# A change to a kernel

A Trainium2 kernel in raw Bass. Each change is traced through the code before it is run; then its result is given, and at the end why.

## The inputs

From the reference program:

~~~python
kernel_name = 'mk_seq_postln_d1_jaxref_r8_4fed11'
~~~

The reference program's inputs, by name, type and shape:

~~~text
L0_attn_x: float32 [4, 512, 256]
L0_attn_W_in: float32 [256, 512]
L0_attn_conv_w: float32 [256, 256, 4]
L0_attn_conv_b: float32 [256]
L0_attn_W_x: float32 [256, 160]
L0_attn_W_dt: float32 [128, 256]
L0_attn_b_dt: float32 [256]
L0_attn_A_log: float32 [256, 16]
L0_attn_D: float32 [256]
L0_attn_W_out: float32 [256, 256]
L0_ffn_w_router: float32 [256]
L0_ffn_wq: float32 [256, 2048]
L0_ffn_bq: float32 [2048]
L0_ffn_wk: float32 [256, 1024]
L0_ffn_bk: float32 [1024]
L0_ffn_wv: float32 [256, 1024]
L0_ffn_bv: float32 [1024]
L0_ffn_wo: float32 [2048, 256]
L0_ffn_w_gate: float32 [256, 1024]
L0_ffn_w_up: float32 [256, 1024]
L0_ffn_w_down: float32 [1024, 256]
L0_ffn_ln1_w: float32 [256]
L0_ffn_ln2_w: float32 [256]
~~~

## The kernel

This version passes the check below. Parts that the changes do not touch are left out, as marked.

~~~python
from contextlib import ExitStack
import numpy as np
import concourse.bass as bass
from concourse import mybir
F32 = mybir.dt.float32
BF16 = mybir.dt.bfloat16
ALU = mybir.AluOpType
ACT = mybir.ActivationFunctionType
AX = mybir.AxisListType
P = 128
HEAD_DIM = 128
N_HEADS = 16
# ... lines 13 to 22 left out
NEG = -1.0e38
FRONT_AT = {
    -24: ("xT0", "xT1"), -23: ("cv0a",), -22: ("cv0b",), -21: ("cv0c",), -20: ("cv0d",), -19: ("cv1a",),
    -18: ("cv1b",), -17: ("cv1c",), -16: ("cv1d",), -13: ("su", "r0", "r1"), -12: ("dt",), -11: ("bc",),
# ... lines 27 to 36 stand in the diff
    14: ("pf",), 15: ("ga", "cs"),
}
NORM_AT = {5: "hs", 6: "hp", 7: "hr", 8: "ht"}
LAST_TAIL = (
# ... lines 41 to 44 left out
NO_FILL = (
    "su", "s1", "s2", "s3", "s4", "s5", "s6", "rs", "y0", "y1", "g0", "g1", "ls0", "ls1",
# ... lines 47 to 50 left out
        self.at = {}
        self.uses = [0] * 8
    def add(self, name, bank):
        self.at[name] = (bank, self.uses[bank])
        self.uses[bank] += 1
# ... lines 56 to 59 left out
def block_kernel(nc, x, W_in, conv_w, conv_b, W_x, W_dt, b_dt, A_log, D, W_out, w_router, wq, bq, wk, bk, wv, bv,
                 wo, w_gate, w_up, w_down, ln1_w, ln2_w, inv_freq, out):
    B, L, DM = x.shape
    DIN, NST = A_log.shape
# ... lines 64 to 66 left out
    C = L // P
    KD = DM // P
    K = max(1, int(L * CAPACITY))
    S = B * K
    ST = S // P
    PAD = TAPS - 1
    NCOL = DM + 1
    HQK = N_HEADS + N_KV
    FC = FF // P
    assert DIN == DM and C == 4 and KD == 2 and DTR == P and K == 64 and ST == 2
    fills = Fills()
    rest = [0]
    held = [None]
    def add_rest(name):
# ... lines 81 to 83 left out
        fills.add(name, bank_no)
        rest[0] += 1
        return bank_no
    def add_pieces(b, pieces):
        for piece in pieces:
            if piece == "cs" and b % 2 == 0:
                continue
            if piece[:2] == "cv":
                if piece[-1] == "a":
                    held[0] = add_rest((piece[:3], b))
                elif piece[-1] == "d":
                    held[0] = None
            elif piece not in NO_FILL:
                add_rest((piece, b))
# ... lines 98 to 100 left out
    add_rest("vec")
    for i in range(4):
        add_rest(("vc", i))
    NPAIR = NST // 2
    T_LAST = B * NST - 1
    NU = 2 * B * NST
    def tails(t):
# ... lines 108 to 124 stand in the diff
        if norms(t) == "ht":
            add_rest(("h1T", 0))
    for piece in LAST_TAIL:
        if piece[0] == "q":
            fills.add(("qk", 0, int(piece[1:])), int(piece[1:]) % 4)
        elif piece[0] == "v":
            fills.add(("v", int(piece[1:])), 4 + int(piece[1:]))
        else:
            add_pieces(B - 1, (piece,))
    fills.add(("h1T", 1), 4)
    for j in range(HQK // 2):
        fills.add(("qk", 1, j), j % 4)
    for p in range(ST):
        fills.add(("selT", p), 4 + p)
    for v in range(2, 4):
        fills.add(("v", v), 6 + v % 2)
    for i in range(N_HEADS + LAG_MIX):
        if i < N_HEADS:
            fills.add(("sc", i), i % 3)
        if 0 <= i - LAG_TURN < N_HEADS:
            fills.add(("pT", i - LAG_TURN), 3 + (i - LAG_TURN) % 2)
        if 0 <= i - LAG_MIX < N_HEADS:
            fills.add(("o", i - LAG_MIX), 5)
    for p in range(ST):
        fills.add(("wo", p), 6 + p)
    fills.add(("h2T", 0), 0)
    PUTS = B * C // 2 // ST
    put_banks = ((5, 0, 6, 7), (1, 2, 3, 4))
    for p in range(ST):
        for f in range(FC):
            if (p, f) == (0, FC - 1):
                fills.add(("h2T", 1), 0)
            fills.add(("gu", p, f), 1 + f % 4)
        fills.add(("dn", p), 6 + p)
        for i in range(PUTS):
            fills.add(("put", PUTS * p + i), put_banks[p][i])
    with ExitStack() as ctx:
        def sb(name, shape, dt=F32):
            return ctx.enter_context(nc.sbuf_tensor(name, shape, dt))
        def sem(name):
            return ctx.enter_context(nc.semaphore(name))
        bank = [ctx.enter_context(nc.psum_tensor(f"bank{i}", [P, 512], F32)) for i in range(8)]
        filled = [sem(f"filled{i}") for i in range(8)]
        drained = [sem(f"drained{i}") for i in range(8)]
        def at(name):
            return bank[fills.at[name][0]]
        def wait_free(pe, name):
            i, k = fills.at[name]
            if k:
                pe.wait_ge(drained[i], k)
        def fill_done(name, ins):
            ins.then_inc(filled[fills.at[name][0]], 1)
        def wait_filled(eng, name):
            i, k = fills.at[name]
            eng.wait_ge(filled[i], k + 1)
        def drain_done(name, ins):
            ins.then_inc(drained[fills.at[name][0]], 1)
        def wait_drained(eng, name):
            i, k = fills.at[name]
            eng.wait_ge(drained[i], k + 1)
# ... lines 185 to 187 left out
        before = sb("before", [P, P])
        earlier = sb("earlier", [P, P], BF16)
# ... lines 190 to 207 left out
        front_a, (conv_t, w_in_s, w_inT, spare) = parts("front_a", [(TAPS, KD, DIN), (KD, 2 * DIN), (KD, DM), (KD, DM)])
        conv_x = conv_raw[:].rearrange("p a b -> p (a b)").rearrange("p (t k o) -> p t k o", t=TAPS, k=KD)
        front_b, (pre, sp_e, delta, xsT) = parts("front_b", [(KD, L)] * 4)
        front_c, (xT, sp_w) = parts("front_c", [(KD, PAD + L), (KD, L)])
        w_x_s = sb("w_x_s", [P, KD, DTR + 2 * NST])
        w_dt_s = sb("w_dt_s", [P, DIN])
        w_out_s = sb("w_out_s", [P, KD, DM])
        NVEC = 5 * KD + N_HEADS + 2 * N_KV
        vec_rows = sb("vec_rows", [NVEC, P])
        vec = sb("vec", [P, NVEC])
        CB, BDT, DSK, LN1, LN2 = (i * KD for i in range(5))
# ... lines 219 to 221 left out
        a_exp = sb("a_exp", [P, 2 * KD, NST])
        a_neg = sb("a_neg", [P, 2 * KD, NPAIR])
        router = sb("router", [P, DM])
# ... lines 225 to 227 left out
        copies = [parts(f"copy{i}", [(KD, L)] * 3 + [(C, DM), (KD, L), (C, DM)]) for i in range(2)]
        silu_r, uT, resT, du_rows = ([copies[i][1][j] for i in range(2)] for j in range(4))
        duT, x_rows = copies[0][1][4:]
        dtT = sb("dtT", [P, L])
        bcT = sb("bcT", [2 * NST, L])
        c_stage = nc.dram_tensor("c_stage", [B, NST, L], F32, kind="Internal").ap()
        b_rows = sb("b_rows", [P, 2, C, NST])
        fold = sb("fold", [P, P // 2])
        NDA, NBU, NH, NZ, NCW = 4, 4, 6, 2, 4
        BU_BANK, Y_BANK = (0, 2, 3, 1), (4, 5)
        loop_buf = sb("loop_buf", [P, NZ * 2 * C * DM + 2 * 2 * KD * L])
        zed = loop_buf[:, 0:NZ * 2 * C * DM].rearrange("p (s c k n d) -> p s c k n d", s=NZ, c=C, k=2 * KD, n=2)
        delta_wide = loop_buf[:, NZ * 2 * C * DM:].rearrange("p (s i l) -> p s i l", s=2, i=2 * KD)
# ... lines 241 to 251 left out
        z = sb("z", [P, C, DM])
# ... lines 253 to 259 left out
        h_buf = sb("h", [P, ST * DM + KD * S])
        change_buf = sb("change", [P, ST * DM])
# ... lines 262 to 273 left out
        bias = sb("bias", [P, N_HEADS, 2])
# ... lines 275 to 279 left out
        w_o = front_b[:, 0:N_HEADS * DM].rearrange("p (h n) -> p h n", h=N_HEADS)
# ... lines 281 to 291 left out
        x_att = state_buf[:, 0:ST * DM].rearrange("p (t d) -> p t d", t=ST)
        gate_s = state_buf[:, ST * DM:ST * DM + 2 * S].rearrange("p (a s) -> p a s", a=2)
        total = loop_buf[:, FC * S:FC * S + B * C * DM].rearrange("p (b c d) -> p b c d", b=B, c=C)
# ... lines 295 to 297 left out
        h_rows = h_buf[:, 0:ST * DM].rearrange("p (t d) -> p t d", t=ST)
        hT = h_buf[:, ST * DM:].rearrange("p (k s) -> p k s", k=KD)
        in_x = [sem(f"in_x{i}") for i in range(2)]
        in_w = {n: sem(f"in_{n}") for n in ("w_in", "conv0", "conv1", "vec", "w_x", "w_dt", "w_out", "a", "router", "freq",
# ... lines 302 to 313 left out
        sp_exp = sem("sp_exp")
        sp_one = sem("sp_one")
        sp_log = sem("sp_log")
# ... lines 317 to 320 left out
        delta_ready = sem("delta_ready")
        z_act = sem("z_act")
        z_dve = sem("z_dve")
        z_pool = sem("z_pool")
        bu_filled = sem("bu_filled")
# ... lines 326 to 332 stand in the diff
        g_ready = sem("g_ready")
        var_ready = sem("var_ready")
        rstd_ready = sem("rstd_ready")
        rows_ready = sem("rows_ready")
# ... lines 337 to 364 left out
        def _(sp):
            def load_x(b):
                if b >= 1:
                    wait_filled(sp, ("xT1", b - 1))
                sp.dma_start(x_rows, x[b].rearrange("(c p) d -> p c d", p=P)).then_inc(in_x[b % 2], 16)
            def load(name, dst, src):
                sp.dma_start(dst, src).then_inc(in_w[name], 16)
# ... lines 372 to 376 left out
            for v, n in ((conv_b, KD), (b_dt, KD), (D, KD), (ln1_w, KD), (ln2_w, KD), (bq, N_HEADS), (bk, N_KV), (bv, N_KV)):
                load("vec", vec_rows[row:row + n, :], v.rearrange("(r p) -> r p", p=P))
                row += n
            load("w_x", w_x_s[:], W_x.rearrange("(k p) n -> p k n", p=P))
            load("w_dt", w_dt_s[:], W_dt)
            for i in range(2):
                load("a", a_exp[i * P // 2:(i + 1) * P // 2, :, :], A_log.rearrange("(k p) n -> p k n", p=P // 2))
            load("freq", freq[:], inv_freq.rearrange("(o n) -> o n", o=1).partition_broadcast(P))
# ... lines 385 to 404 stand in the diff
                if g >= NCW:
                    sp.wait_ge(weighed, 2 * (g - NCW + 1))
# ... lines 407 to 425 stand in the diff
            load("w_v", w_v, wv.rearrange("(k p) n -> p k n", p=P))
            widen_c(B * NPAIR - 3)
            load("w_o", w_o, wo.rearrange("(h p) n -> p h n", p=P))
            widen_c(B * NPAIR - 2)
            load("w_dn", w_dn, w_down.rearrange("(f p) n -> p f n", p=P))
            widen_c(B * NPAIR - 1)
            wait_drained(sp, ("o1", B - 2))
            load("w_qk", w_qk[:, :, 0:N_HEADS * HEAD_DIM], wq.rearrange("(k p) n -> p k n", p=P))
            load("w_qk", w_qk[:, :, N_HEADS * HEAD_DIM:], wk.rearrange("(k p) n -> p k n", p=P))
            sp.wait_ge(scanned, NU)
            sp.wait_ge(weighed, B * NST)
            load("w_gu", w_gu[:, :, 0:FF], w_gate.rearrange("(k p) n -> p k n", p=P))
            load("w_gu", w_gu[:, :, FF:], w_up.rearrange("(k p) n -> p k n", p=P))
            for b in range(B):
                sp.wait_ge(out_ready, b + 1)
                if b < B - 1:
                    sp.dma_start(out[b].rearrange("(c p) d -> p c d", p=P), out_rows[:, b]).then_inc(stored, 16)
            for i in range(2):
                if i == 1:
                    sp.wait_ge(last_ready, 1)
                rows = out[B - 1, 2 * i * P:2 * (i + 1) * P].rearrange("(c p) d -> p c d", p=P)
                sp.dma_start(rows, out_rows[:, B - 1, 2 * i:2 * i + 2]).then_inc(stored, 16)
            sp.wait_ge(stored, 16 * (B + 1))
        @block.tensor
        def _(pe):
# ... lines 451 to 453 left out
            def convolve(b, o, quarter):
                name = (f"cv{o}", b)
                if quarter == 0:
                    wait_free(pe, name)
                    wait_drained(pe, ("xT0", b))
                    wait_drained(pe, ("xT1", b))
# ... lines 460 to 468 left out
            def front(b, piece):
                o = int(piece[-1]) if piece[-1].isdigit() else 0
                name = (piece, b)
                if piece in NO_FILL:
                    return
                if piece[:2] == "cv":
                    return convolve(b, int(piece[2]), "abcd".index(piece[3]))
                wait_free(pe, name)
                t = at(name)
                if piece in ("xT0", "xT1"):
                    pe.wait_ge(in_x[b % 2], 16 * (b // 2 + 1))
                    for c in range(C):
                        mm = turn(t[:, c * P:(c + 1) * P], x_rows[:, c, o * P:(o + 1) * P])
                elif piece in ("r0", "r1"):
                    wait_drained(pe, ("xT0", b))
                    wait_drained(pe, ("xT1", b))
                    for k in range(KD):
                        mm = pe.matmul(t[:], w_in_s[:, k, DIN + o * P:DIN + (o + 1) * P], xT[:, k, PAD:],
                                       start=(k == 0), stop=(k == KD - 1))
                elif piece == "dt":
                    pe.wait_ge(in_w["w_x"], 16)
                    pe.wait_ge(u_ready, b + 1)
                    for k in range(KD):
                        mm = pe.matmul(t[:], w_x_s[:, k, 0:DTR], uT[b % 2][:, k, :], start=(k == 0), stop=(k == KD - 1))
                elif piece == "bc":
                    for k in range(KD):
                        mm = pe.matmul(t[0:2 * NST, :], w_x_s[:, k, DTR:DTR + 2 * NST], uT[b % 2][:, k, :],
                                       start=(k == 0), stop=(k == KD - 1))
                elif piece == "cr":
                    wait_drained(pe, ("bc", b))
                    for c in range(C):
                        mm = pe.transpose(t[:, c * 2 * NST:(c + 1) * 2 * NST], bcT[:, c * P:(c + 1) * P],
                                          ident[0:2 * NST, 0:2 * NST])
                elif piece in ("du0", "du1"):
                    pe.wait_ge(du_ready, KD * (b + 1))
                    for i in range(2):
                        c = 2 * o + i
                        for k in range(KD):
                            a = i * DM + k * P
                            mm = turn(t[:, a:a + P], duT[:, k, c * P:(c + 1) * P])
                elif piece in ("dl0", "dl1"):
                    pe.wait_ge(in_w["w_dt"], 16)
                    wait_drained(pe, ("dt", b))
                    mm = pe.matmul(t[:], w_dt_s[:, o * P:(o + 1) * P], dtT[:], start=True, stop=True)
                fill_done(name, mm)
            def tail(b, piece):
# ... lines 515 to 520 left out
                if piece in ("o0", "o1"):
# ... lines 522 to 524 left out
                    for i in range(2):
                        cols = slice((2 * o + i) * P, (2 * o + i + 1) * P)
                        for k in range(KD):
                            mm = pe.matmul(t[:, i * DM:(i + 1) * DM], gT[:, k, cols], w_out_s[:, k, :],
                                           start=(k == 0), stop=(k == KD - 1))
                        for k in range(KD):
                            a = i * DM + k * P
                            mm = pe.matmul(t[:, a:a + P], resT[b % 2][:, k, cols], ident[:], start=False,
                                           stop=True, skip_group_check=True)
                elif piece == "sb":
                    for c in range(C):
                        pe.wait_ge(x1_ready, 2 * b + c // 2 + 1)
                        mm = pe.matmul(t[:, c * P:(c + 1) * P], x1[:, C * b + c, DM:DM + 1].to_broadcast([P, P]), ident[:],
# ... lines 538 to 554 left out
                            mm = pe.matmul(t[:, i * P:(i + 1) * P], tab[:, c, :], onehot[:, b // 2, c, :],
                                           start=(c == 0), stop=(c == C - 1))
                fill_done(name, mm)
            def turn_bu(u):
                g, k = u // 4, u % 4
                if u >= NBU:
                    pe.wait_ge(scanned, u - NBU + 1)
                for c in range(C):
                    if k == 0:
                        if g == 0 and c >= C // 2:
                            pe.wait_ge(z_dve, 2 * (c - C // 2 + 1))
                        elif c == C - 1:
                            pe.wait_ge(z_pool, g)
                        else:
                            pe.wait_ge(z_act, z_count(g, c))
                    mm = turn(bank[BU_BANK[u % NBU]][:, c * P:(c + 1) * P],
                              zed[:, g % NZ, c, k].rearrange("p n d -> p (n d)"))
                mm.then_inc(bu_filled, 1)
            def add_states(t):
                b, m, h = t // NST, t % NST // 2, t % 2
# ... lines 575 to 577 left out
                for j in range(2):
                    mm = pe.matmul(bank[Y_BANK[h]][j * P // 2:(j + 1) * P // 2, :], fold[:], state[t % NH][:, j, :],
                                   start=(m == 0), stop=(m == NPAIR - 1))
# ... lines 581 to 622 left out
            for i in range(KD):
                for j in range(KD):
                    a = i * DM + j * P
                    mm = turn(at("wT")[:, a:a + P], w_in_s[:, j, i * P:(i + 1) * P])
            fill_done("wT", mm)
            wait_free(pe, "vec")
            pe.wait_ge(in_w["vec"], 16 * 8)
            fill_done("vec", pe.transpose(at("vec")[:, 0:NVEC], vec_rows[:], ident[0:NVEC, 0:NVEC]))
# ... lines 631 to 636 left out
                for i in range(KD):
                    mm = pe.matmul(at(("vc", v))[:].rearrange("p (t o) -> p t o", t=2), w_inT[:, i, j * P:(j + 1) * P],
                                   conv_t[:, k:k + 2, i, :], start=(i == 0), stop=(i == KD - 1))
                fill_done(("vc", v), mm)
# ... lines 641 to 653 stand in the diff
                if t >= LAG_ADD:
                    add_states(t - LAG_ADD)
                for b, piece in tails(t):
                    tail(b, piece)
                if 2 * t + 3 < NU:
                    turn_bu(2 * t + 3)
                for b, piece in fronts(t):
                    front(b, piece)
# ... lines 662 to 712 left out
            def project(h, p):
# ... lines 714 to 716 left out
                mm = pe.matmul(at(("wo", p))[:, 0:DM], oT[:, h, p * P:(p + 1) * P], w_o[:, h, :],
# ... lines 718 to 742 left out
            def down(p):
                wait_free(pe, ("dn", p))
                for f in range(FC):
                    pe.wait_ge(m_ready, p * FC + f + 1)
                    mm = pe.matmul(at(("dn", p))[:, 0:DM], mT[:, f, p * P:(p + 1) * P], w_dn[:, f, :],
                                   start=(f == 0), stop=(f == FC - 1))
                fill_done(("dn", p), mm)
            def put_back(i):
# ... lines 751 to 756 left out
                for j in range(2):
                    c = (2 * i + j) % C
                    mm = pe.matmul(at(name)[:, j * DM:(j + 1) * DM], selT[r:r + K, p, c * P:(c + 1) * P],
# ... lines 760 to 773 left out
        def _(act):
            seq = [0]
            def link(ins):
                seq[0] += 1
                ins.then_inc(act_seq, 1)
                act.wait_ge(act_seq, seq[0])
# ... lines 780 to 784 left out
            def front(b, piece):
                o = int(piece[-1]) if piece[-1].isdigit() else 0
                name = (piece, b)
                if piece in ("xT0", "xT1"):
# ... lines 789 to 791 left out
                elif piece in ("r0", "r1"):
# ... lines 793 to 800 left out
                elif piece in ("cv0d", "cv1d"):
                    o = int(piece[2])
                    if b == 0 and o == 0:
                        wait_drained(act, "vec")
                    if b >= 1:
                        act.wait_ge(res_ready, b)
                    copy_out((piece[:3], b), xsT[:, o, :], func=ACT.Identity, bias=vec[:, CB + o:CB + o + 1])
# ... lines 808 to 810 left out
                elif piece == "su":
# ... lines 812 to 817 left out
                    elif b == 1:
                        wait_drained(act, ("r1", 0))
# ... lines 820 to 822 left out
                elif piece == "bc":
                    if b >= 1:
                        wait_filled(act, ("cr", b - 1))
                        act.wait_ge(c_staged, 16 * b)
                    copy_out(name, bcT[:], at(name)[0:2 * NST, :])
                elif piece == "cr":
                    copy_out(name, b_rows[:, b % 2], at(name)[:, 0:C * 2 * NST].rearrange("p (c n) -> p c n", c=C)[:, :, 0:NST])
                elif piece in ("du0", "du1"):
                    copy_out(name, flat(du_rows[b % 2][:, 2 * o:2 * o + 2, :]))
# ... lines 832 to 856 stand in the diff
                    act.activation(delta, sp_w, ACT.Ln).then_inc(sp_log, KD)
            def rope_tables():
                half = HEAD_DIM // 2
                act.wait_ge(angles, 1)
                ang = z[:, 0:2, :].rearrange("p a b -> p (a b)").rearrange("p (c f) -> p c f", c=C)
                for tab, f0, sign in ((cos_tab, 0, 1.0), (sin_tab, half, -1.0)):
                    act.activation(tab[:, :, 0:half], ang[:, :, f0:f0 + half], ACT.Sin, scale=sign).then_inc(tables, 1)
                    act.activation(tab[:, :, half:], ang[:, :, f0:f0 + half], ACT.Sin).then_inc(tables, 1)
            def tail(b, piece):
# ... lines 866 to 872 left out
                elif piece in ("la0", "la1"):
# ... lines 874 to 876 left out
                    for c in range(2 * o, 2 * o + 2):
                        ins = act.activation(x1[:, C * b + c, 0:DM], z[:, c, :], ACT.Identity, scale=rstd[:, 0, c:c + 1],
                                             bias=shift[:, 0, c:c + 1])
# ... lines 880 to 884 left out
                elif piece == "cs" and b % 2 == 1:
                    wait_filled(act, name)
                    act.activation(cosT[:, (b // 2) * P:(b // 2 + 1) * P], at(name)[:, 0:P], ACT.Copy)
                    drain_done(name, act.activation(sinT[:, (b // 2) * P:(b // 2 + 1) * P], at(name)[:, P:2 * P], ACT.Copy))
            def make_z(g, c):
                b, m = g // NPAIR, g % NPAIR
                if c == 0:
                    for i in range(2):
                        wait_drained(act, (f"du{i}", b))
                    wait_drained(act, ("cr", b))
                    if g >= NZ:
                        act.wait_ge(bu_filled, 4 * (g - NZ + 1))
                for i in range(2):
                    n = 2 * m + i
                    act.activation(zed[:, g % NZ, c, :, i, :], du_rows[b % 2][:, c, :].rearrange("p (k d) -> p k d", k=2 * KD), ACT.Copy,
# ... lines 900 to 907 stand in the diff
                               scale=a_neg[:, k, m:m + 1]).then_inc(decay_made, 1)
            def rows_to_T(name, w):
                p = name[1]
                wait_filled(act, name)
                for k in range(KD):
                    last = act.activation(hT[:, k, p * P:(p + 1) * P], at(name)[:, k * P:(k + 1) * P], ACT.Copy,
                                          scale=vec[:, w + k:w + k + 1])
                drain_done(name, last)
            def exchange(p, j):
# ... lines 917 to 919 left out
                if i0 == 0:
                    act.wait_ge(summed, B * NST)
# ... lines 922 to 927 left out
            def copy_v(v):
                if v == 0:
                    wait_filled(act, ("du1", B - 1))
# ... lines 931 to 940 left out
            copy_out("vec", vec[:], at("vec")[:, 0:NVEC])
            wait_drained(act, "vec")
            act.activation(bias_swap[0:HEAD_DIM // 2, :], vec[HEAD_DIM // 2:, BQ:BQ + HQK], ACT.Copy)
            act.activation(bias_swap[HEAD_DIM // 2:, :], vec[0:HEAD_DIM // 2, BQ:BQ + HQK], ACT.Copy).then_inc(bias_swapped, 1)
            act.wait_ge(in_w["a"], 32)
            link(act.activation(a_exp[:], a_exp[:], ACT.Exp))
            for i in range(2):
                half = slice(i * P // 2, (i + 1) * P // 2)
                act.activation(a_neg[half], a_exp[half].rearrange("p k (m n) -> p k m n", n=2)[:, :, :, i], ACT.Copy,
                               scale=-1.0).then_inc(a_ready, 1)
            for v in range(4):
# ... lines 952 to 960 stand in the diff
            make_z(0, 0)
            make_z(0, 1)
# ... lines 963 to 969 stand in the diff
                if t % 2 == 0 and t < T_LAST - 1:
                    for c in range(C - 1):
                        make_z(t // 2 + 1, c)
                for b, piece in tails(t):
                    tail(b, piece)
                for b, piece in fronts(t):
                    front(b, piece)
# ... lines 977 to 992 left out
            scale = float(HEAD_DIM) ** -0.5
            for i in range(N_HEADS + LAG_MIX):
                if i < N_HEADS:
# ... lines 996 to 1000 left out
                    act.activation(probs[:, h % 3, 0:P], at(("sc", h))[:, 0:P], ACT.Exp, bias=bias[:, h, 0:1],
                                   scale=scale, accum_out=sums[:, h, 0:1])
                    drain_done(("sc", h), act.activation(probs[:, h % 3, P:], at(("sc", h))[:, P:P + S], ACT.Exp,
                                                         bias=bias[:, h, 1:2], scale=scale, accum_out=sums[:, h, 1:2]))
                if i >= LAG_MIX:
                    h = i - LAG_MIX
                    w = BV + h // (N_HEADS // N_KV)
                    copy_out(("o", h), oT[:, h, :], at(("o", h))[:, 0:S], func=ACT.Identity, bias=vec[:, w:w + 1])
            act.activation(gate[:, :, 0:1], sel[:, :, DM:DM + 1], ACT.Exp, scale=-1.0).then_inc(gate_exp, 1)
# ... lines 1010 to 1019 left out
            for b in range(B):
                act.wait_ge(shift_ready, b + 1)
                act.wait_ge(out_rstd, b + 1)
                for c in range(C if b < B - 1 else 2):
                    ins = act.activation(out_rows[:, b, c, :], total[:, b, c, :], ACT.Identity,
                                         scale=rstd[:, b, c:c + 1], bias=shift[:, b, c:c + 1])
                ins.then_inc(out_ready, 1)
        @block.vector
        def _(dve):
            seq = [0]
            def link(ins):
                seq[0] += 1
                ins.then_inc(dve_seq, 1)
                dve.wait_ge(dve_seq, seq[0])
            def scan(u):
                t, j = u // 2, u % 2
                dve.wait_ge(bu_filled, u + 1)
                dve.wait_ge(decay_made, u + 1)
                if t >= NH and j == 0:
                    dve.wait_ge(summed, t - NH + 1)
# ... lines 1040 to 1067 stand in the diff
                                             op1=ALU.add).then_inc(sp_max, KD)
                elif piece == "s5" and b == 1:
                    dve.wait_ge(sp_max, KD * (b + 1))
                    dve.wait_ge(sp_rest, b)
                    dve.tensor_tensor(delta, delta, sp_e, ALU.add).then_inc(delta_ready, KD)
                elif piece == "s6" and b == 1:
                    dve.wait_ge(delta_ready, KD * (b + 1))
                    dve.wait_ge(u_ready, b + 1)
                    wait_filled(dve, ("du1", b - 1))
                    dve.tensor_tensor(duT, delta, uT[b % 2], ALU.mult).then_inc(du_ready, KD)
            def tail(b, piece):
                o = int(piece[-1]) if piece[-1].isdigit() else 0
                name = (piece, b)
                if piece in ("y0", "y1"):
                    dve.wait_ge(summed, NST * (b + 1) - 1 + o)
                    if b >= 1:
                        wait_filled(dve, ("o1", b - 1))
                    dve.scalar_tensor_tensor(out=gT[:, o, :], in0=uT[b % 2][:, o, :], scalar=vec[:, DSK + o:DSK + o + 1],
                                             in1=bank[Y_BANK[o]][:], op0=ALU.mult, op1=ALU.add).then_inc(y_taken, 1)
# ... lines 1087 to 1089 left out
                elif piece in ("lx0", "lx1"):
# ... lines 1091 to 1093 left out
                    for c in range(2 * o, 2 * o + 2):
                        ins = dve.tensor_tensor_reduce(junk[:, c % 2, (c // 2) * DM:(c // 2 + 1) * DM], x1[:, C * b + c, 0:DM],
                                                       router[:], 1.0, 0.0, ALU.mult, ALU.add, x1[:, C * b + c, DM:DM + 1])
                    ins.then_inc(x1_ready, 1)
                elif piece in ("k0", "k1", "k2", "k3"):
# ... lines 1099 to 1102 left out
                    score = x1[:, C * b + c, DM:DM + 1]
# ... lines 1104 to 1109 left out
                    ins = dve.scalar_tensor_tensor(out=junk[:, 1, a:a + P], in0=at(name)[:, a:a + P], scalar=score,
                                                   in1=earlier[:], op0=ALU.is_equal, op1=ALU.mult,
# ... lines 1112 to 1116 left out
                    link(dve.tensor_reduce(rank_sum[:], ranks[:].rearrange("p a c -> p c a"), AX.X, ALU.add))
                    dve.tensor_scalar(chosen[:], rank_sum[:], float(K), None, ALU.is_lt).then_inc(chosen_ready, 1)
                    dve.wait_ge(chosen_ready, b + 1)
                    link(dve.tensor_scalar(offset[:], chosen[:], -1000.0, 1000.0, ALU.mult, ALU.add))
# ... lines 1121 to 1128 left out
            def layer_norm_stats(rows, first, signal, slot=0):
                chunks = range(first, first + rows.shape[1])
                for c in chunks:
                    ins = dve.bn_stats(stats[:, c, :], rows[:, c - first, :])
                link(ins)
# ... lines 1134 to 1136 left out
            def norm_sum(p):
                for b in (2 * p, 2 * p + 1):
                    wait_drained(dve, ("ga", b))
                dve.tensor_tensor_reduce(h_rows[:, p, :], sel[:, p, 0:DM], sel[:, p, 0:DM], 1.0, 0.0, ALU.mult, ALU.add,
                                         ss[:, p:p + 1]).then_inc(sel_stat, 1)
            def norm_rows(p):
                dve.wait_ge(sel_stat, p + 1)
                dve.wait_ge(sel_rstd, p + 1)
                dve.tensor_scalar(h_rows[:, p, :], sel[:, p, 0:DM], rrms[:, p:p + 1], None, ALU.mult).then_inc(h_ready, 1)
            def rotate(p, j):
# ... lines 1147 to 1153 left out
                if i0 == 0:
                    dve.wait_ge(summed, B * NST)
# ... lines 1156 to 1158 left out
                for i in range(2):
                    w = BQ + 2 * j + i
                    ins = dve.scalar_tensor_tensor(out=qk_raw[:, i0 % NQK, i, :], in0=at(name)[:, i * P:(i + 1) * P],
                                                   scalar=vec[:, w:w + 1], in1=cosT[:, tokens], op0=ALU.add, op1=ALU.mult)
                drain_done(name, ins)
                for i in range(2):
                    part = qk_swap[:, i0 % NQK, i, :]
                    ins = dve.scalar_tensor_tensor(out=part, in0=part, scalar=bias_swap[:, 2 * j + i:2 * j + i + 1],
                                                   in1=sinT[:, tokens], op0=ALU.add, op1=ALU.mult)
# ... lines 1168 to 1173 left out
            for c in range(C):
                for f0 in (0, half):
                    ins = dve.tensor_scalar(ang[:, c, f0:f0 + half], freq[:], token_no[:, c:c + 1], None, ALU.mult)
            link(ins)
            link(dve.tensor_scalar(turns[:, :, 0:half], ang[:, :, 0:half], 1.0 / TWO_PI, 0.25, ALU.mult, ALU.add))
            link(dve.tensor_scalar(turns[:, :, half:], ang[:, :, half:], 1.0 / TWO_PI, None, ALU.mult))
            link(dve.tensor_scalar(turns, turns, ROUND, None, ALU.add))
            link(dve.tensor_scalar(turns, turns, -ROUND, None, ALU.add))
            for part in two_pi_parts():
                link(dve.scalar_tensor_tensor(out=ang, in0=turns, scalar=-part, in1=ang, op0=ALU.mult, op1=ALU.add))
# ... lines 1184 to 1209 left out
            scale = float(HEAD_DIM) ** -0.5
            for i in range(N_HEADS + LAG_TURN):
                if i < N_HEADS:
# ... lines 1213 to 1216 left out
                    dve.tensor_scalar(bias[:, h, :], top[:, h, :], -scale, None, ALU.mult).then_inc(top_ready, 1)
# ... lines 1218 to 1227 left out
            for p in range(ST):
                wait_filled(dve, ("wo", p))
                drain_done(("wo", p), dve.tensor_tensor(x_att[:, p, :], at(("wo", p))[:, 0:DM], sel[:, p, 0:DM], ALU.add))
# ... lines 1231 to 1241 left out
                dve.tensor_scalar(h_rows[:, p, :], x_att[:, p, :], rrms[:, p:p + 1], None, ALU.mult).then_inc(h_ready, 1)
            dve.wait_ge(h_ready, 2 * ST)
            for p in range(ST):
                ins = dve.tensor_tensor(x_att[:, p, :], x_att[:, p, :], sel[:, p, 0:DM], ALU.subtract)
# ... lines 1246 to 1276 left out
            def make_shift(b, chunks=slice(0, C)):
                dve.scalar_tensor_tensor(out=shift[:, b, chunks], in0=mv[:, b, chunks, 0], scalar=-1.0,
                                         in1=rstd[:, b, chunks], op0=ALU.mult, op1=ALU.mult).then_inc(shift_ready, 1)
# ... lines 1280 to 1312 left out
        def _(pool):
            seq = [0]
            def link(ins):
                seq[0] += 1
                ins.then_inc(pool_seq, 1)
                pool.wait_ge(pool_seq, seq[0])
# ... lines 1319 to 1335 left out
            def front(b, piece):
                if piece == "rs":
                    for name in ("xT0", "xT1", "cv0", "cv1"):
                        wait_drained(pool, (name, b))
                    if b >= 2:
                        wait_filled(pool, ("o1", b - 2))
                    pool.tensor_tensor(resT[b % 2], xT[:, :, PAD:], xsT, ALU.add).then_inc(res_ready, 1)
                elif b == 0:
                    return
                elif piece == "s2":
                    pool.wait_ge(sp_exp, KD * (b + 1))
                    pool.tensor_scalar(sp_w, sp_e, 1.0, 1.0, ALU.add, ALU.mult).then_inc(sp_one, KD)
                elif piece == "s3":
                    pool.wait_ge(sp_one, KD * (b + 1))
                    pool.wait_ge(sp_log, KD * (b + 1))
                    link(pool.tensor_scalar(sp_w, sp_w, -1.0, 1.0, ALU.add, ALU.mult))
                    pool.tensor_tensor(sp_e, sp_e, sp_w, ALU.subtract).then_inc(sp_rest, 1)
                elif piece == "s5" and b > 1:
                    pool.wait_ge(sp_rest, b)
                    pool.wait_ge(sp_max, KD * (b + 1))
                    pool.tensor_tensor(delta, delta, sp_e, ALU.add).then_inc(delta_ready, KD)
                    pool.wait_ge(delta_ready, KD * (b + 1))
                elif piece == "s6" and b > 1:
                    pool.wait_ge(u_ready, b + 1)
                    wait_filled(pool, ("du1", b - 1))
                    pool.tensor_tensor(duT, delta, uT[b % 2], ALU.mult).then_inc(du_ready, KD)
            def weigh(t):
# ... lines 1363 to 1366 left out
                pool.tensor_tensor(state[t % NH], state[t % NH], c_wide[g % NCW].unsqueeze(1).to_broadcast([P, 2, L]),
                                   ALU.mult).then_inc(weighed, 1)
            def make_z(g):
                b, m, c = g // NPAIR, g % NPAIR, C - 1
                wait_drained(pool, ("du1", b))
                wait_drained(pool, ("cr", b))
# ... lines 1373 to 1375 left out
                rows = du_rows[b % 2][:, c, :].rearrange("p (k d) -> p k d", k=2 * KD).unsqueeze(2).to_broadcast(shape)
                cols = b_rows[:, b % 2, c, 2 * m:2 * m + 2].unsqueeze(1).unsqueeze(3).to_broadcast(shape)
                pool.tensor_tensor(zed[:, g % NZ, c], rows, cols, ALU.mult).then_inc(z_pool, 1)
# ... lines 1379 to 1381 left out
            def rms(count, halves):
                pool.wait_ge(sel_stat, count)
                inv_sqrt(rrms[:, halves], ss[:, halves], RMS_EPS, 1.0 / DM).then_inc(sel_rstd, 1)
# ... lines 1385 to 1391 left out
            def tail(b, piece):
                if piece in ("g0", "g1"):
# ... lines 1394 to 1397 left out
                    else:
                        wait_drained(pool, ("r1", b))
                    tokens = slice(o * 2 * P, (o + 1) * 2 * P)
                    pool.tensor_tensor(gT[:, :, tokens], gT[:, :, tokens], silu_r[b % 2][:, :, tokens], ALU.mult).then_inc(g_ready, 1)
# ... lines 1402 to 1436 left out
            for h in range(N_HEADS):
                pool.wait_ge(rsum_ready, h + 1)
                pool.tensor_scalar(probs[:, h % 3, 0:P], probs[:, h % 3, 0:P], rsum[:, h, 0:1], 1.0, ALU.mult,
                                   ALU.mult).then_inc(normed, 1)
                pool.tensor_scalar(probs[:, h % 3, P:], probs[:, h % 3, P:], rsum[:, h, 1:2], 1.0, ALU.mult,
                                   ALU.mult).then_inc(normed, 1)
# ... lines 1443 to 1468 left out
~~~

## The check

Each version is built for the chip and then run in the instruction-level simulator with its race detector on. The run must end, and the outputs must be finite and agree with the reference within bounds. A version can fail by a data race, a semaphore race, a deadlock, NaN or inf, wrong values, a read of memory that it has not written, or a refusal by the build. The simulator fills memory that was never written with NaN and refuses most reads of bytes that still belong to an earlier tile.

## Change 1, to the kernel above

~~~diff
--- before.py
+++ after.py
@@ -27,10 +27,9 @@
     -10: ("rs", "cr", "dl0", "dl1"), -9: ("s1",), -8: ("s2",), -7: ("s3",), -6: ("s4",), -5: ("s5", "s6"),
     -3: ("du0", "du1"),
 }
-FIRST_FRONT = ("xT0", "xT1", "cv0a", "cv0b", "cv0c", "cv0d", "cv1a", "cv1b", "cv1c", "cv1d", "su", "dt", "bc",
-               "cr", "dl0", "dl1", "rs", "s1", "r0", "r1", "s3")
-EARLY = ("xT0", "xT1", "cv0a", "cv0b", "cv0c", "cv0d", "cv1a")
-FIRST_BU = ("cv0c", "cv0d")
+FIRST_FRONT = ("xT0", "xT1", "cv0a", "cv0b", "cv0c", "cv0d", "cv1a", "cv1b", "cv1c", "cv1d", "su", "dt", "dl0",
+               "dl1", "bc", "rs", "s3", "r0", "r1", "cr")
+EARLY = ("xT0", "xT1", "cv0a", "cv0b")
 TAIL_AT = {
     2: ("y0", "y1", "g0", "g1"), 4: ("o0",), 5: ("o1",), 6: ("ls0", "ls1"), 7: ("lp0", "lp1"),
     8: ("la0", "la1"), 9: ("lx0", "lx1"), 10: ("sb",), 11: ("k0",), 12: ("k1",), 13: ("k2", "k3"),
@@ -108,17 +107,15 @@
         b, n = t // NST, t % NST
         return [(b - 1, piece) for piece in TAIL_AT.get(n, ())] if b >= 1 else []
     def fronts(t):
-        late = {"cv1b": -16, "cv1c": -15, "cv1d": -14}
+        late = {"cv0c": -16, "cv0d": -16, "cv1a": -15, "cv1b": -15, "cv1c": -14, "cv1d": -13}
         return [(b, piece) for b in range(B - 1, 0, -1) for off in sorted(FRONT_AT) for piece in FRONT_AT[off]
                 if b * NST + (late.get(piece, off) if b == 1 else off) == t and not (b == 1 and piece in EARLY)]
     def norms(t):
         return NORM_AT.get(t - (B - 1) * NST)
     add_pieces(0, FIRST_FRONT)
-    for piece in EARLY:
-        add_pieces(1, (piece,))
-        if piece == "cv0b":
-            add_pieces(0, ("du0",))
-            fills.add(("du1", 0), 1)
+    add_pieces(0, ("du0",))
+    fills.add(("du1", 0), 1)
+    add_pieces(1, EARLY)
     for t in range(B * NST):
         for b, piece in tails(t) + fronts(t):
             add_pieces(b, (piece,))
@@ -326,7 +323,7 @@
         weighed = sem("weighed")
         summed = sem("summed")
         y_taken = sem("y_taken")
-        in_delta = [sem(f"in_delta{i}") for i in range(2)]
+        in_delta = [[sem(f"in_delta{i}_{k}") for k in range(2 * KD)] for i in range(2)]
         c_staged = sem("c_staged")
         in_c = [sem(f"in_c{i}") for i in range(NCW)]
         decay_made = sem("decay_made")
@@ -385,20 +382,21 @@
             load("w_out", w_out_s[:], W_out.rearrange("(k p) n -> p k n", p=P))
             load("router", router[:], w_router.rearrange("(o n) -> o n", o=1).partition_broadcast(P))
             load_x(1)
-            def widen_delta(b):
+            def widen_delta(b, h):
                 if b >= 2:
                     sp.wait_ge(decay_made, 2 * NST * (b - 1))
-                for h in range(KD):
-                    sp.wait_ge(delta_ready, KD * b + h + 1)
-                    for j in range(2):
-                        for i in range(2):
-                            sp.dma_start(delta_wide[i * P // 2:(i + 1) * P // 2, b % 2, 2 * h + j, :],
-                                         delta[j * P // 2:(j + 1) * P // 2, h, :]).then_inc(in_delta[b % 2], 16)
+                sp.wait_ge(delta_ready, KD * b + h + 1)
+                for j in range(2):
+                    k = 2 * h + j
+                    for i in range(2):
+                        sp.dma_start(delta_wide[i * P // 2:(i + 1) * P // 2, b % 2, k, :],
+                                     delta[j * P // 2:(j + 1) * P // 2, h, :]).then_inc(in_delta[b % 2][k], 16)
+            def stage_c(b):
+                wait_drained(sp, ("bc", b))
+                sp.dma_start(c_stage[b], bcT[NST:, :]).then_inc(c_staged, 16)
             def widen_c(g):
                 b, m = g // NPAIR, g % NPAIR
                 if m == 0:
-                    wait_drained(sp, ("bc", b))
-                    sp.dma_start(c_stage[b], bcT[NST:, :]).then_inc(c_staged, 16)
                     sp.wait_ge(c_staged, 16 * (b + 1))
                 if g == 0:
                     wait_filled(sp, ("vc", 3))
@@ -407,19 +405,24 @@
                 for i in range(2):
                     sp.dma_start(c_wide[g % NCW][i * P // 2:(i + 1) * P // 2, :],
                                  c_stage[b, 2 * m + i:2 * m + i + 1, :].partition_broadcast(P // 2)).then_inc(in_c[g % NCW], 16)
+            widen_delta(0, 0)
+            stage_c(0)
+            widen_delta(0, 1)
             for g in range(NCW):
                 widen_c(g)
-            widen_delta(0)
             load_x(2)
             for g in range(NCW, B * NPAIR - 3):
                 if g % NPAIR == 0:
-                    widen_delta(g // NPAIR)
+                    for h in range(KD):
+                        widen_delta(g // NPAIR, h)
+                    stage_c(g // NPAIR)
                 if g == NPAIR:
                     load_x(3)
                 widen_c(g)
             wait_filled(sp, ("r1", B - 1))
             wait_filled(sp, ("du1", B - 1))
-            sp.wait_ge(in_delta[(B - 1) % 2], 16 * 8 * (B // 2))
+            for landed in in_delta[(B - 1) % 2]:
+                sp.wait_ge(landed, 32 * (B // 2))
             sp.wait_ge(sp_max, KD * B)
             sp.wait_ge(du_ready, KD * B)
             sp.wait_ge(res_ready, B)
@@ -641,13 +644,13 @@
             for piece in FIRST_FRONT:
                 front(0, piece)
             pe.wait_ge(consts, N_CONST)
+            front(0, "du0")
+            front(0, "du1")
             for piece in EARLY:
                 front(1, piece)
-                if piece == "cv0b":
-                    front(0, "du0")
-                    front(0, "du1")
-                elif piece in FIRST_BU:
-                    turn_bu(FIRST_BU.index(piece))
+                if piece == "xT1":
+                    turn_bu(0)
+                    turn_bu(1)
             for t in range(B * NST):
                 if 2 * t + 2 < NU:
                     turn_bu(2 * t + 2)
@@ -832,25 +835,26 @@
                 elif piece in ("dl0", "dl1"):
                     if b >= 1:
                         act.wait_ge(sp_max, KD * b)
+                    else:
+                        wait_filled(act, name)
+                        link(act.activation(delta[:, o, :], at(name)[:], ACT.Abs, bias=vec[:, BDT + o:BDT + o + 1]))
+                        act.activation(sp_e[:, o, :], delta[:, o, :], ACT.Exp, scale=-1.0).then_inc(sp_exp, 1)
                     copy_out(name, pre[:, o, :], func=ACT.Identity, bias=vec[:, BDT + o:BDT + o + 1])
+                    if b == 0 and o == 1:
+                        act.wait_ge(sp_one, 1)
+                        act.activation(delta[:, 0, :], sp_w[:, 0, :], ACT.Ln).then_inc(sp_log, 1)
                 elif piece == "s1":
                     wait_drained(act, ("dl0", b))
-                    if b == 0:
-                        for h in range(KD):
-                            wait_drained(act, (f"dl{h}", 0))
-                            link(act.activation(delta[:, h, :], pre[:, h, :], ACT.Abs))
-                            act.activation(sp_e[:, h, :], delta[:, h, :], ACT.Exp, scale=-1.0).then_inc(sp_exp, 1)
-                        return
                     wait_drained(act, ("dl1", b))
                     act.wait_ge(du_ready, KD * b)
-                    act.wait_ge(in_delta[(b - 1) % 2], 16 * 8 * ((b + 1) // 2))
+                    for landed in in_delta[(b - 1) % 2]:
+                        act.wait_ge(landed, 32 * ((b + 1) // 2))
                     link(act.activation(delta, pre, ACT.Abs))
                     act.activation(sp_e, delta, ACT.Exp, scale=-1.0).then_inc(sp_exp, KD)
                 elif piece == "s3":
                     if b == 0:
-                        for h in range(KD):
-                            act.wait_ge(sp_one, h + 1)
-                            act.activation(delta[:, h, :], sp_w[:, h, :], ACT.Ln).then_inc(sp_log, 1)
+                        act.wait_ge(sp_one, KD)
+                        act.activation(delta[:, 1, :], sp_w[:, 1, :], ACT.Ln).then_inc(sp_log, 1)
                         return
                     act.wait_ge(sp_one, KD * (b + 1))
                     act.wait_ge(sp_exp, KD * (b + 1))
@@ -900,8 +904,8 @@
                                    scale=b_rows[:, b % 2, c, n:n + 1]).then_inc(z_act, 1)
             def make_decay(u):
                 b, m, k = u // (2 * NST), u // 4 % NPAIR, u % 4
-                if u % (2 * NST) == 0:
-                    act.wait_ge(in_delta[b % 2], 16 * 8 * (b // 2 + 1))
+                if m == 0:
+                    act.wait_ge(in_delta[b % 2][k], 32 * (b // 2 + 1))
                 if u >= NDA:
                     act.wait_ge(scanned, u - NDA + 1)
                 act.activation(decay[:, u % NDA, :], delta_wide[:, b % 2, k, :], ACT.Exp,
@@ -952,9 +956,6 @@
                 j, k = v // 2, 2 * (v % 2)
                 copy_out(("vc", v), conv_x[:, k:k + 2, j, :], at(("vc", v))[:].rearrange("p (t o) -> p t o", t=2))
             for piece in FIRST_FRONT:
-                if piece == "s3":
-                    front(1, "xT0")
-                    front(1, "xT1")
                 front(0, piece)
             front(0, "du0")
             front(0, "du1")
@@ -963,7 +964,8 @@
             act.wait_ge(a_ready, 2)
             make_decay(0)
             make_decay(1)
-            front(1, "cv0d")
+            front(1, "xT0")
+            front(1, "xT1")
             for t in range(B * NST):
                 for u in range(2 * t + 2, min(2 * t + 4, NU)):
                     make_decay(u)
@@ -1040,28 +1042,36 @@
                 dve.tensor_tensor_scan(state[t % NH][:, j, :], decay[:, u % NDA, :], bank[BU_BANK[u % NBU]][:], 0.0,
                                        ALU.mult, ALU.add).then_inc(scanned, 1)
             def make_z(c):
+                wait_filled(dve, ("du1", 0))
+                wait_drained(dve, ("cr", 0))
+                a = (c - C // 2) * DM
+                rows = at(("du1", 0))[:, a:a + DM].rearrange("p (k d) -> p k d", k=2 * KD)
                 for i in range(2):
-                    wait_drained(dve, (f"du{i}", 0))
-                wait_drained(dve, ("cr", 0))
-                for i in range(2):
-                    dve.tensor_scalar(zed[:, 0, c, :, i, :], du_rows[0][:, c, :].rearrange("p (k d) -> p k d", k=2 * KD), b_rows[:, 0, c, i:i + 1], None,
-                                      ALU.mult).then_inc(z_dve, 1)
+                    dve.tensor_scalar(zed[:, 0, c, :, i, :], rows, b_rows[:, 0, c, i:i + 1], None, ALU.mult).then_inc(z_dve, 1)
             def front(b, piece):
                 if piece == "s3" and b == 0:
-                    for h in range(KD):
-                        w, e, v = sp_w[:, h, :], sp_e[:, h, :], pre[:, h, :]
+                    w, e, v = ([buf[:, h, :] for h in range(KD)] for buf in (sp_w, sp_e, pre))
+                    def add_one(h):
                         dve.wait_ge(sp_exp, h + 1)
-                        dve.tensor_scalar(w, e, 1.0, None, ALU.add).then_inc(sp_one, 1)
+                        dve.tensor_scalar(w[h], e[h], 1.0, None, ALU.add).then_inc(sp_one, 1)
                         dve.wait_ge(sp_one, h + 1)
-                        link(dve.scalar_tensor_tensor(out=e, in0=w, scalar=-1.0, in1=e, op0=ALU.add, op1=ALU.subtract))
-                        link(dve.scalar_tensor_tensor(out=e, in0=v, scalar=0.0, in1=e, op0=ALU.max, op1=ALU.subtract))
-                    for h in range(KD):
+                        link(dve.scalar_tensor_tensor(out=e[h], in0=w[h], scalar=-1.0, in1=e[h], op0=ALU.add, op1=ALU.subtract))
+                    def take_max(h):
+                        wait_drained(dve, (f"dl{h}", 0))
+                        link(dve.scalar_tensor_tensor(out=e[h], in0=v[h], scalar=0.0, in1=e[h], op0=ALU.max, op1=ALU.subtract))
+                    def finish(h):
                         dve.wait_ge(sp_log, h + 1)
-                        dve.tensor_tensor(delta[:, h, :], delta[:, h, :], sp_e[:, h, :], ALU.add).then_inc(delta_ready, 1)
+                        dve.tensor_tensor(delta[:, h, :], delta[:, h, :], e[h], ALU.add).then_inc(delta_ready, 1)
                         dve.wait_ge(delta_ready, h + 1)
                         dve.sem_inc(sp_max, 1)
                         dve.wait_ge(u_ready, 1)
                         dve.tensor_tensor(duT[:, h, :], delta[:, h, :], uT[0][:, h, :], ALU.mult).then_inc(du_ready, 1)
+                    add_one(0)
+                    take_max(0)
+                    add_one(1)
+                    finish(0)
+                    take_max(1)
+                    finish(1)
                 elif piece == "s4" and b > 0:
                     dve.wait_ge(sp_log, KD * (b + 1))
                     dve.scalar_tensor_tensor(out=delta, in0=pre, scalar=0.0, in1=delta, op0=ALU.max,
~~~

### Trace

1. The diff, hunk by hunk.
 - FIRST_FRONT is reordered (dl0, dl1 before bc; cr last; s1 gone) and EARLY is cut to xT0, xT1, cv0a, cv0b.
 - `fronts` gets a new `late` table for b == 1. The bank planner puts du0, du1 of batch 0 before EARLY.
 - `in_delta` becomes 2 × 4 semaphores.
 - SP: `widen_delta(b, h)`, a separate `stage_c`, new order, and one wait turned into a loop.
 - PE: du0, du1, then EARLY, with turn_bu(0) and turn_bu(1) after xT1.
 - ACT: softplus of batch 0 folded into dl0/dl1 and s3; `make_decay` waits per k; xT0/xT1 of batch 1 move after the decays; cv0d goes.
 - DVE: `make_z` reads PSUM du1; s3 is restructured.

2. Do the fill plan and PE agree? Planner: FIRST_FRONT(0), "vec"/"vc" earlier, du0, du1 on bank 1, then EARLY(1), then tails + fronts per t. PE: FIRST_FRONT, du0, du1, xT0, xT1, turn_bu(0), turn_bu(1), cv0a, cv0b. The fill order matches. BU banks 0, 2, 3, 1 are not counted in `fills`. turn_bu(0) writes bank 0, turn_bu(1) bank 2, turn_bu(2) bank 3, turn_bu(3) bank 1. du1 on bank 1 is therefore shared with BU slot 3.

3. DVE now reads du1 from bank 1 in `make_z`: `rows = at(("du1", 0))[:, a:a + DM]`. Is its last read ordered before turn_bu(3) overwrites bank 1? In turn_bu(3), g = 0, k = 3, so no z wait of its own. PE's turn_bu(0) has k = 0, g = 0 and waits `z_dve` 2*(c-2+1): c = 2 waits 2, c = 3 waits 4. DVE emits i = 0, 1 for c = 2 and 3, four increments. So all four reads finish before PE proceeds past turn_bu(0). ACT drains du1 too: does its copy finish before turn_bu(3)? ACT make_z(0,0) waits `wait_drained(act, ("du1", b))` before the z_act increments, which turn_bu(0) waits on. Ordered.

4. DVE and ACT both read bank 1 du1 now: a PSUM bank conflict? Both are released by the du1 fill. ACT: `copy_out(("du1",0), du_rows...)` after wait_filled. DVE: `wait_filled(dve, ("du1", 0))` and `wait_drained(dve, ("cr", 0))`. Nothing makes DVE wait for du1's drain. The Trainium skill's PSUM page states that ScalarE-read with VectorE-read on one bank × quadrant collides. So the question is whether ACT's copy of du1 can overlap DVE's read. On ACT the order is FIRST_FRONT ending in cr, then `front(0, "du0")`, `front(0, "du1")`. DVE needs cr drained, which is earlier on ACT, and du1 filled. ACT then copies du0 and du1. Once PE fills du1, both may start at once: ACT when du0's copy ends, DVE at once. No semaphore orders them in printed lines.

5. Does the check count two reads in one bank as a fault? The check's class B lists a PSUM bank conflict, yet the race detector orders accesses of the same memory, and two reads are normally no race. Compare with code that passes: in the tail loop, are there other ACT/DVE reads of one bank? `("qk", ...)`: lines left out, where `exchange` on ACT reads at(name) and `rotate` on DVE reads `at(name)[:, i * P:(i + 1) * P]` and calls drain_done; ACT's exchange reads the same fill for the swapped half (qk_swap). Whether those are ordered is hidden at the left-out lines. For "sc", the DVE takes the max and ACT then exps, ordered by top_ready. The answer stays open: a hazard by the page, unknown by the simulator.

6. The drain count of bank 1: du1 is drained once by ACT. PE's next counted fill in bank 1 waits drained for ACT only, but turn_bu(0) already gated DVE's reads. EARLY's xT0, xT1 come before turn_bu(0); can they land in bank 1? `add_rest` lines are left out; it rotates rest banks. BU_BANK uses 0–3 and Y_BANK 4, 5, so rest is plausibly 6 and 7. The diff adds "du1" explicitly at bank 1 and du0 by rest, which fits.

7. Does du0 need cr? Order on PE: FIRST_FRONT includes "cr" with `wait_drained(pe, ("bc", b))`. ACT drains bc at its place. Rest banks alternate 6/7: sequence su is NO_FILL; fills xT0, xT1, cv0, cv1, dt, dl0, dl1, bc, r0, r1, cr, du0. A held bank for cv0 from a to d: cv0 of batch 1 is now held from EARLY's cv0a through t = 0's cv0c, cv0d (b*NST - 16 = 0). With NST = 16 (from -16 mapping to t = 0; offsets reach -24). Between, tails for b = 0 are empty. At t = 0 cv0c, cv0d; t = 1 cv1a, cv1b; t = 2 cv1c; t = 3 cv1d and su, r0, r1 at -13.

8. Sorting at t = 3: `for off in sorted(FRONT_AT) for piece in FRONT_AT[off]`. cv1d has offset -16 in FRONT_AT and comes before -13. Good. At t = 1 cv1a (-19) precedes cv1b (-18). At t = 0 cv0c precedes cv0d. PE, ACT and planner use the same list. For b = 2, t = 32-24 = 8 onwards, unchanged.

9. ACT xT0/xT1 of batch 1 after make_decay(1): PE's cv0a waits `wait_drained(pe, ("xT0", b))`. PE's xT0 fill needs a free bank (the drain of cr, done by ACT earlier). turn_bu(0) comes before cv0a and needs z_act from ACT make_z(0,0), (0,1), before xT0's copy on ACT. ACT make_decay(0) waits in_delta[0][0] ≥ 32: SP's widen_delta(0,0) after delta_ready 1. make_decay(1) waits in_delta[0][1] ≥ 32, also h = 0. DVE finish(0) gives delta_ready 1. No cycle: finish(0) needs sp_log 1, from ACT dl1. xT overwrite of batch 0's xT: the ACT lines 789–791 are left out; pool's `rs` reads xT of batch 0, and PE's r0, r1 too, both earlier.

10. Deadlock in ACT dl1: `act.wait_ge(sp_one, 1)`, sp_one comes from DVE add_one(0), needing sp_exp 1 from dl0. DVE s3 place: DVE front(0, "s3") only. take_max(0) waits dl0 drained: ACT copy_out follows. add_one(1) needs sp_exp 2 from ACT dl1, before its copy. finish(0) needs sp_log 1, after dl1's copy. take_max(1) dl1 drained: done. ACT s3 waits sp_one KD = 2. All progress. du_ready 2 is reached by finish.

11. Data in softplus. delta[:, o] = |x+b|; sp_e = exp(-|.|). ACT Exp of delta then Ln writes delta[:, 0]: same engine, WAR. ACT Ln for o = 0 waits sp_one ≥ 1, whose DVE waited sp_exp 1, so Exp had completed. For half 1, sp_one 2 likewise. e reads: out e = (w-1) - e, then e = max(v,0) - e; delta + e. That is ln(w) + max - ((w-1) - e). Same algebra as before. sp_e half 0 written by ACT, DVE reads after sp_exp 1. `link` uses dve_seq waits. finish(0) reads e[0] linked. Counts: sp_exp 2, sp_one 2, sp_log 2, KD each, matching later KD*(b+1). sp_max gets 1 per finish; `dve.wait_ge(delta_ready, h + 1)` precedes.

12. `pre`, `sp_e`, `delta` share front_b; `xT`, `sp_w` front_c. ACT's Abs reads PSUM dl with `bias=vec`; fine for an ACT operand. Is vec visible to ACT? At cv0d, `wait_drained(act, "vec")`. The dl read happens before copy_out's drain; same engine, FIFO, so the drain after the second read implies the first linked. In s3's add, delta is in front_b over regions for w_o only later.

13. The removed s1 from FIRST_FRONT: s1 with b = 0 is now never called. `front(0,"s1")` was NO_FILL; DVE calls s3. Pool's list: pool's front returns for b == 0 except rs. Fine.

14. duT = copies[0][4], x_rows = copies[0][5]; duT is separate. DVE writes duT[:, h]; PE waits du_ready 2.

15. SP order: widen_delta(0,0), stage_c(0), widen_delta(0,1), widen_c(0..3). stage_c waits bc drained; ACT drains bc after dl1. widen_delta(0,1) waits delta_ready 2: DVE finish(1) needs ACT s3, after bc, rs; no dependency on SP. widen_c(0) waits c_staged 16 and vc 3 filled. load_x(1) precedes and waits `xT1` of batch 0 filled. In the main loop at g = 8: widen_delta(1, 0) and (1, 1), then stage_c(1), before load_x(3). stage_c earlier was inside widen_c, after the same widen_delta. ACT's bc waits c_staged 16*b; SP's stage of b - 1 precedes. load_x(2) precedes the loop as before.

16. in_delta counts: each (slot, k) gets 2 DMAs × 16 = 32 per use. make_decay: m == 0 means u%32 in 0..3, k = 0..3, waits 32*(b//2+1). s1 for b: `32 * ((b + 1) // 2)` with slot (b-1)%2: b = 1 → slot 0, 32; b = 2 → slot 1, 32; b = 3 → slot 0, 64. Correct. End: slot 1, 32*(4//2) = 64. Later decays on k read without new waits, same engine after m = 0. The second use of slot's semaphore: widen_delta waits decay_made 32*(b-1), which follows waits on 32. For 16 increments each of two DMAs sharing one semaphore, only the full 32 is waited on.

17. decay_made wait in widen_delta at h = 1 is repeated; harmless. Semaphores: 8 instead of 2, against the 256 on the core, of which some are reserved. The named total cannot be counted here, but the printed arrays are far below it.

18. make_z(c) on DVE: b_rows scalars, in0 PSUM at [P, 256] viewed `(k d)` with k = 4, d = 64, out SBUF: legal. Content: du1 holds c = 2, 3, offset i*DM: a = (c-2)*256. Correct. b_rows comes from ACT's cr, waited. `du_rows` for pool and ACT still copied.

19. turn_bu(1) before cv0a: u = 1 has g = 0, k = 1, no wait, and bank 2 was used by whom? Setup fills such as the left-out "wT" in rest banks. Turn_bu(2) at t = 0 bank 3. Removing FIRST_BU leaves u = 0, 1 once, then 2t+2, 2t+3: complete. In the old code turn_bu(0) was at cv0c; now it stalls PE earlier, but ACT make_z does not need EARLY. pool z: c == 3, g = 0 uses z_dve. Good.

20. Weighing. The riskiest new access is DVE's PSUM read of bank 1 beside ACT's du1 copy (step 4). Both are reads, with the same data, so no value changes in order; the page calls it a collision on the chip, but the simulator's treatment of two reads is not printed. The overwrite of bank 1 is closed by `pe.wait_ge(z_dve, 2 * (c - C // 2 + 1))`. No cycle or miscount was found elsewhere. The forecast is a pass, with the read-read bank conflict as the main rival.

Verdict before the run: it passes the check (chance of passing: 66 in 100).

### Result

The version failed with a data race.

~~~text
PsumBankConflict: PSUM bank conflict (core 0): DVE READ(bank1) and the earlier Activation READ(bank1) both use PSUM bank 1, partitions 0-31, and nothing orders them: the earlier instruction is Activation instruction #43 and engine DVE is only synchronized with Activation instructions through #41.
Prior Instruction I-2530 : ACT Activation wait:S[filled1]>=1 out=[dt.float32@copy0_set+3584:[[6144, 128], [1, 512]]] in=[dt.float32@bank1_set:[[512, 128], [1, 512]], 0, 1, 0] func=ActivationFunctionType.Copy  update:S[drained1]++1
Current Instruction I-3704 : DVE TensorScalarPtr wait:S[drained6]>=11 out=[dt.float32@loop_buf_set+1024:[[8192, 128], [128, 4], [1, 64]]] in=[dt.float32@bank1_set:[[512, 128], [1, 256]], dt.float32@b_rows_set+32:[[128, 128], [1, 1]]] op0=AluOpType.mult reverse0=False op1=AluOpType.bypass reverse1=False apply_transpose=False is_tensor_scalar_addr=False is_scalar_tensor_tensor=False is_tensor_tensor_scan=False negate_second_output=False  update:S[z_dve]++1
~~~

## Trying a fix

Step 4 found it. Activation #43 is `("du1", 0)`'s copy from bank 1 into `copy0_set`, signalling `drained1`; DVE's I-3704 waits `drained6` for `cr`, reaching only #41. DVE's `wait_filled` must become a drain wait; the direct PSUM read stays, and ACT gains no wait.

~~~diff
--- before.py
+++ after.py
@@ -1043,5 +1043,5 @@
                                        ALU.mult, ALU.add).then_inc(scanned, 1)
             def make_z(c):
-                wait_filled(dve, ("du1", 0))
+                wait_drained(dve, ("du1", 0))
                 wait_drained(dve, ("cr", 0))
                 a = (c - C // 2) * DM
~~~

The drain count on bank 1 puts ACT's copy before DVE's reads, and `z_dve` still holds `turn_bu(0)`, hence `turn_bu(3)`, behind all four of them. ACT reaches that copy after `cr` without needing `z_dve`, so no cycle appears in the printed lines. No count or space changes. The remaining risk is a fault that the first stop hid, such as one in the moved batch 1 pieces or the reordered SP transfers, whose partner lines are partly left out. Chance of passing: 84 in 100.

The patched version passed the check.

The run confirms that the drain wait orders the two reads. The patched version was not run on a chip. The patch cures the fault; it gives up the overlap of DVE's reads with ACT's `du1` copy, while the PSUM read stays. "must become a drain wait" is too strong: holding ACT's copy for DVE's reads would order them too.

## Why change 1 failed

The rule comes from the message and agrees with the PSUM page: accesses by two engines to one bank and quadrant must be ordered, even when both are reads.

Before the change DVE's `make_z` waited for both `du` drains and read `du_rows` in SBUF. That kept DVE from reading `du1`'s fill in bank 1 at all, and the drain wait that protected the SBUF data went away together with the SBUF read.

A chip would be exposed too (not run): the PSUM page measured ScalarE and VectorE reads colliding, with an error status and mostly wrong data, when the two overlap.

The trace in hindsight. Step 4 had the exact pair and the right conclusion: no printed semaphore orders them. Step 5 then dropped it with "two reads are normally no race" and left the answer as "unknown by the simulator". Its statement that "The check's class B lists a PSUM bank conflict" has no support: the printed check names no classes and no bank conflict, only a data race among its faults. Its appeal to the qk tiles settled nothing.

Step 20 rests on a false claim: "Both are reads, with the same data, so no value changes in order". The PSUM page says colliding readers mostly get wrong data, so equal contents protect nothing.

Step 3 holds, but it orders PE's overwrite after the reads and says nothing about the two readers. The printed `wait_drained(dve, ("cr", 0))`, beside ACT's order cr, du0, du1, was enough to forecast a failure by an unordered access. The patched version passed with that pair alone ordered, so no second fault showed in this check.

To carry over. When a change moves a consumer from an SBUF copy to the PSUM bank behind it, check that its read is ordered against the copying engine's read of that bank, since two reads by ScalarE and VectorE also collide.
